# A change to a kernel

A Trainium2 kernel in Tile for eight cores. Each change is traced through the code before it is run; then its result is given, and at the end why.

## The inputs

From the reference program:

~~~python
kernel_name = 'mk_xattn_ffn_d1_seqx_r4_5bc9c3'
~~~

The reference program's inputs, by name, type and shape, before any split over the cores:

~~~text
x: bfloat16 [4, 512, 512]
ctx_2048: bfloat16 [4, 512, 512]
L0_ffn_W1: bfloat16 [2048, 512]
L0_ffn_W2: bfloat16 [512, 2048]
L0_ffn_W3: bfloat16 [2048, 512]
~~~

## The kernel

This version passes the check below.

~~~python
import ml_dtypes
import numpy as np
import concourse.bass as bass
from concourse import mybir
from concourse.libnrt import CoreAddress, get_dma_mask_from_physical, logical_to_physical_core_id
BF = mybir.dt.bfloat16
F32 = mybir.dt.float32
ALU = mybir.AluOpType
ACTF = mybir.ActivationFunctionType
AX = mybir.AxisListType
ENG = mybir.EngineType
GROUPS = [list(range(8))]
SPLIT = float(2**20 + 1)
SUBN = 1.5 * 2.0**14
def input_shard_spec():
    s = ("core_a", "core_b", "hbm")
    return {
        "x": (("core_a", "core_b"), "hbm", None),
        "ctx_2048": (("core_a", "core_b"), None, "hbm"),
        "L0_ffn_W1": (s, None),
        "L0_ffn_W3": (s, None),
        "L0_ffn_W2": (s, None),
    }
def _hadamard(n):
    i = np.arange(n)
    bits = np.array([[bin(a & b).count("1") & 1 for b in i] for a in i])
    return 1.0 - 2.0 * bits
def _constants():
    ident = np.eye(128)
    h128 = _hadamard(128)
    h16 = np.kron(np.eye(8), _hadamard(16))
    return np.concatenate([ident, h16, h128, np.ones((128, 128))], axis=1).astype(ml_dtypes.bfloat16)
def _route(arm, rank):
    phys = logical_to_physical_core_id(arm.logical - arm.logical % 8 + rank, arm.node_id_4)
    to = CoreAddress.from_physical(phys)
    return dict(pid=to.pnc, routing_id=to.rid, dma_engine_mask=get_dma_mask_from_physical(arm.pa.phys, phys))
def _arrivals(arm):
    base = arm.logical - arm.logical % 8
    total = 0
    for r in range(8):
        src = logical_to_physical_core_id(base + r, arm.node_id_4)
        total += bin(get_dma_mask_from_physical(src, arm.pa.phys)).count("1")
    return total
def kernel(tc, ins, outs):
    nc = tc.nc
    x, ctx = ins["x"], ins["ctx_2048"]
    w1, w3, w2 = ins["L0_ffn_W1"], ins["L0_ffn_W3"], ins["L0_ffn_W2"]
    out = outs[0]
    consts = nc.inline_tensor(_constants(), name="consts_bf")
    with (
        tc.sbuf_pool(name="sb", bufs=1) as sb,
        tc.sbuf_pool(name="wk", bufs=2) as wk,
        tc.sbuf_pool(name="hid", bufs=16) as hidp,
        tc.psum_pool(name="ptp", bufs=2) as ptp,
        tc.psum_pool(name="pmm", bufs=4) as pmm,
        tc.psum_pool(name="pac", bufs=1) as pac,
    ):
        ct = sb.tile([128, 4, 256], BF, name="ct")
        cv = ctx[0].rearrange("(n p) f -> p n f", p=128)
        nc.scalar.dma_start(out=ct[:, 0:2, :], in_=cv[:, 0:2, :])
        nc.sync.dma_start(out=ct[:, 2:4, :], in_=cv[:, 2:4, :])
        m = nc.sync.partition_id() % 2
        off = [nc.sync.snap(m * 256), nc.sync.snap(256 - m * 256)]
        xs = sb.tile([128, 2, 512], BF, name="xs")
        for h in range(2):
            nc.sync.dma_start(
                out=xs[:, :, h * 256 : h * 256 + 256],
                in_=x[0, :, bass.ds(off[h], 256)].rearrange("(t p) f -> p t f", p=128),
            )
        cb = sb.tile([128, 512], BF, name="cb")
        nc.scalar.dma_start(out=cb[:], in_=consts[:, :])
        ident, b16, h128, ones = (cb[:, i * 128 : i * 128 + 128] for i in range(4))
        wn = sb.tile([128, 2, 2, 512], BF, name="wn")
        for i, w in enumerate((w1, w3)):
            nc.scalar.dma_start(out=wn[:, :, i, :], in_=w[:, :].rearrange("(j p) f -> p j f", p=128))
        w2n = sb.tile([128, 8, 128], BF, name="w2n")
        nc.sync.dma_start(out=w2n[:], in_=w2[:, :].flatten().rearrange("(t p f) -> p t f", t=8, p=128))
        xt = sb.tile([128, 2, 512], BF, name="xt")
        nc.sync.dma_start(out=xt[:], in_=x[0].rearrange("(t p) f -> p t f", p=128))
        warm = sb.tile([128, 1], F32, name="warm")
        nc.vector.memset(warm[:], 0.0)
        warm2 = sb.tile([128, 1], F32, name="warm2")
        nc.scalar.activation(out=warm2[:], in_=warm[:], func=ACTF.Silu)
        mhalf = sb.tile([128, 1], F32, name="mhalf")
        nc.gpsimd.memset(mhalf[:], -0.5)
        wp = [[sb.tile([128, 4, 128], BF, name=f"wp{j}{i}") for i in range(2)] for j in range(2)]
        wall = [[sb.tile([128, 8, 4, 128], BF, name=f"wall{j}{i}") for i in range(2)] for j in range(2)]
        w2p = sb.tile([128, 16, 64], BF, name="w2p")
        w2all = sb.tile([128, 8, 16, 64], BF, name="w2all")
        wq = [sb.tile([128, 2, 512], BF, name=f"wq{i}") for i in range(2)]
        NP = 2
        PW = 512 // NP
        g0 = sb.tile([128, 8, 512], BF, name="g0")
        g1 = [sb.tile([128, 8, PW], BF, name=f"g1{i}") for i in range(NP)]
        with (
            tc.collective(
                replica_groups=GROUPS,
                shared_outs=[wall[j][i][:] for j in range(2) for i in range(2)]
                + [w2all[:], wq[1][:], g0[:]] + [g[:] for g in g1],
                sems=7 + NP,
            ) as cc,
            tc.manual_schedule(engines={ENG.PE, ENG.Activation, ENG.DVE, ENG.Pool}),
        ):
            sem_w, sem_w2, sem_q, sem_g0, sem_g1 = cc.sems[0:4], cc.sems[4], cc.sems[5], cc.sems[6], cc.sems[7:]
            def round_q(y, q, name, eng):
                d = wk.tile([128, 512], F32, name="d" + name)
                eng.scalar_tensor_tensor(out=d[:], in0=y, scalar=SPLIT, in1=y, op0=ALU.mult, op1=ALU.subtract)
                h = wk.tile([128, 512], BF, name="h" + name)
                eng.scalar_tensor_tensor(out=h[:], in0=y, scalar=SPLIT, in1=d[:], op0=ALU.mult, op1=ALU.subtract)
                eng.tensor_scalar(out=q, in0=h[:], scalar1=SUBN, scalar2=-SUBN, op0=ALU.add, op1=ALU.add)
            def ln_stats(src, name):
                st = wk.tile([128, 6], F32, name="st" + name)
                nc.vector.bn_stats(out=st[:], in_=src)
                return st
            def ln_small(st, name):
                mv = wk.tile([128, 2], F32, name="mv" + name)
                nc.vector.bn_aggr(out=mv[:], in_=st[:])
                ve = wk.tile([128, 1], F32, name="ve" + name)
                nc.vector.tensor_scalar_add(out=ve[:], in0=mv[:, 1:2], scalar1=1e-5)
                nm = wk.tile([128, 1], F32, name="nm" + name)
                nc.vector.tensor_scalar_mul(out=nm[:], in0=mv[:, 0:1], scalar1=-1.0)
                return nm, ve
            def ln_rs(ve, name):
                rs = wk.tile([128, 1], F32, name="rs" + name)
                nc.gpsimd.tensor_tensor(out=rs[:], in0=ve[:], in1=mhalf[:], op=ALU.pow)
                return rs
            cmx = sb.tile([128, 8], BF, name="cmx")
            def ctx_max(u):
                nc.vector.tensor_reduce(
                    out=cmx[:, 4 * u : 4 * u + 4],
                    in_=ct[:, 2 * u : 2 * u + 2, :].rearrange("p n (k f) -> p (n k) f", f=128),
                    axis=AX.X, op=ALU.max, apply_absolute_value=True,
                )
            def ctx_src(u):
                return ct[:, 2 * u : 2 * u + 2, :].rearrange("p n f -> p (n f)")
            cy = [sb.tile([128, 512], F32, name=f"cy{u}") for u in range(2)]
            cq = [sb.tile([128, 512], BF, name=f"cq{u}") for u in range(2)]
            def ctx_transpose(u):
                ps = ptp.tile([128, 4, 128], BF, name="ps_tp")
                for b in range(4):
                    nc.tensor.transpose(ps[:, b, :], cq[u][:, b * 128 : b * 128 + 128], ident)
                return ps
            def ctx_evict(u, ps, b, eng):
                n = 2 * u + b // 2
                o = wq[0][:, b % 2, n * 128 : n * 128 + 128]
                sc = cinv[:, 4 * u + b : 4 * u + b + 1]
                if eng is nc.scalar:
                    nc.scalar.activation(out=o, in_=ps[:, b, :], func=ACTF.Copy, scale=sc)
                else:
                    nc.vector.tensor_scalar_mul(out=o, in0=ps[:, b, :], scalar1=sc)
            xqT = [sb.tile([128, 4, 128], BF, name=f"xqT{t}") for t in range(2)]
            def x_center(t, nm, rs):
                xn = wk.tile([128, 512], F32, name="xn")
                nc.vector.tensor_scalar(
                    out=xn[:], in0=xs[:, t, :], scalar1=nm[:], scalar2=rs[:], op0=ALU.add, op1=ALU.mult
                )
                am = wk.tile([128, 4], F32, name="am")
                nc.vector.tensor_reduce(
                    out=am[:], in_=xn[:].rearrange("p (k f) -> p k f", f=128), axis=AX.X, op=ALU.max,
                    apply_absolute_value=True,
                )
                safe = wk.tile([128, 4], F32, name="safe")
                nc.vector.tensor_scalar_max(out=safe[:], in0=am[:], scalar1=1e-4)
                r = wk.tile([128, 4], F32, name="r")
                nc.vector.reciprocal(out=r[:], in_=safe[:])
                s = wk.tile([128, 4], F32, name="s")
                nc.vector.tensor_scalar_mul(out=s[:], in0=r[:], scalar1=448.0)
                inv = wk.tile([128, 4], F32, name="inv")
                nc.vector.tensor_scalar_mul(out=inv[:], in0=safe[:], scalar1=1.0 / 448.0)
                return xn, s, inv
            def x_scale(xn, s):
                y = wk.tile([128, 512], F32, name="y")
                for k in range(4):
                    ks = slice(k * 128, k * 128 + 128)
                    nc.scalar.activation(out=y[:, ks], in_=xn[:, ks], func=ACTF.Copy, scale=s[:, k : k + 1])
                return y
            def x_quant(y, inv):
                q = wk.tile([128, 512], BF, name="q")
                round_q(y[:], q[:], "x", nc.vector)
                dq = wk.tile([128, 512], BF, name="dq")
                for k in range(4):
                    ks = slice(k * 128, k * 128 + 128)
                    nc.vector.tensor_scalar_mul(out=dq[:, ks], in0=q[:, ks], scalar1=inv[:, k : k + 1])
                return dq
            def x_transpose(t, dq):
                ps = ptp.tile([128, 4, 128], BF, name="ps_tp")
                for k in range(4):
                    nc.tensor.transpose(ps[:, k, :], dq[:, k * 128 : k * 128 + 128], ident)
                nc.scalar.copy(out=xqT[t][:], in_=ps[:])
            def w_transpose(j, i):
                ps = pmm.tile([128, 4, 128], BF, name="mm")
                for k in range(4):
                    nc.tensor.transpose(ps[:, k, :], wn[:, j, i, k * 128 : (k + 1) * 128], ident)
                return ps
            def w_evict(j, i, ps):
                nc.scalar.copy(out=wp[j][i][:], in_=ps[:])
            def w_send(j, i):
                cc.remote_dma_broadcast_einops(
                    wall[j][i][:].rearrange("p r b c -> p r (b c)"), wp[j][i][:].rearrange("p b c -> p (b c)"),
                    remote_sem=sem_w[2 * j + i], repeat="R p f -> S p R f",
                )
            y2 = sb.tile([128, 8, 128], BF, name="y2")
            def w2_high(g):
                ps = pmm.tile([128, 4, 128], F32, name="mm")
                for t in range(4):
                    nc.tensor.matmul(ps[:, t, :], lhsT=w2n[:, g * 4 + t, :], rhs=b16, start=True, stop=True)
                nc.scalar.copy(out=y2[:, g * 4 : g * 4 + 4, :], in_=ps[:])
            def w2_low(g):
                ps = pmm.tile([128, 32, 16], F32, name="mm")
                nc.tensor.matmul(
                    ps[:].rearrange("p a b -> p (a b)"), lhsT=h128,
                    rhs=y2[:, g * 4 : g * 4 + 4, :].rearrange("p a b -> p (a b)"), start=True, stop=True,
                )
                nc.scalar.mul(
                    out=w2p[:, :, g * 32 : g * 32 + 32].rearrange("p h d -> p d h"), in_=ps[:],
                    mul=float(1.0 / np.sqrt(2048.0)),
                )
            px = [pac.tile([128, 512], F32, name=f"px{t}") for t in range(2)]
            x1nT = [sb.tile([128, 4, 128], BF, name=f"x1nT{t}") for t in range(2)]
            def x1_own(t):
                nc.tensor.matmul(px[t][:], lhsT=ident, rhs=xt[:, t, :], start=True, stop=False)
                for k in range(2):
                    nc.tensor.matmul(px[t][:], lhsT=xqT[t][:, k, :], rhs=wq[0][:, k, :], start=False, stop=False)
            def x1_peer(t):
                for k in range(2, 4):
                    nc.tensor.matmul(
                        px[t][:], lhsT=xqT[t][:, k, :], rhs=wq[1][:, k - 2, :], start=False, stop=(k == 3)
                    )
            def x1_norm(t):
                st = ln_stats(px[t][:], "b")
                nm, ve = ln_small(st, "b")
                rs = ln_rs(ve, "b")
                x1n = wk.tile([128, 512], BF, name="x1n")
                nc.vector.tensor_scalar(
                    out=x1n[:], in0=px[t][:], scalar1=nm[:], scalar2=rs[:], op0=ALU.add, op1=ALU.mult
                )
                return x1n
            def x1_transpose(t, x1n):
                pt = ptp.tile([128, 4, 128], BF, name="ps_tp")
                for k in range(4):
                    nc.tensor.transpose(pt[:, k, :], x1n[:, k * 128 : (k + 1) * 128], ident)
                nc.scalar.copy(out=x1nT[t][:, 0:2, :], in_=pt[:, 0:2, :])
                nc.vector.tensor_copy(out=x1nT[t][:, 2:4, :], in_=pt[:, 2:4, :])
            hid = {}
            def up(t, j, r2):
                ps = pmm.tile([128, 2, 2, 128], F32, name="mm")
                for i in range(2):
                    for c in range(2):
                        for k in range(4):
                            nc.tensor.matmul(
                                ps[:, i, c, :], lhsT=wall[j][i][:, 2 * r2 + c, k, :], rhs=x1nT[t][:, k, :],
                                start=(k == 0), stop=(k == 3),
                            )
                sg = wk.tile([128, 2, 128], BF, name="sg")
                nc.scalar.activation(out=sg[:], in_=ps[:, 0, :, :], func=ACTF.Silu)
                h = hidp.tile([128, 2, 128], BF, name="h")
                nc.vector.tensor_tensor(out=h[:], in0=ps[:, 1, :, :], in1=sg[:], op=ALU.mult)
                for c in range(2):
                    hid[t, 2 * (2 * r2 + c) + j] = h[:, c, :]
            order = [2 * r + j for j in range(2) for r in range(8)]
            def down(t, lo, w):
                for n, c in enumerate(order):
                    nc.tensor.matmul(
                        px[t][:, lo : lo + w], lhsT=hid[t, c],
                        rhs=w2all[:, lo // 64 : (lo + w) // 64, c, :], start=False, stop=(n == 15),
                        skip_group_check=True,
                    )
            ov = out[:, :, :].flatten().rearrange("(r t p d) -> t p r d", r=8, t=2, p=128)
            def gather(dst, src, sem, dram):
                for arm in tc.SwitchCoreId([ENG.Pool]):
                    cc.remote_dma(dst(arm.logical % 8), src, remote_sem=sem, **_route(arm, 0))
                for arm in tc.SwitchCoreId([ENG.Pool]):
                    if arm.logical % 8 == 0:
                        cc.wait_inc(sem, _arrivals(arm), acquire=[dst(slice(0, 8))])
                for arm in tc.SwitchCoreId([ENG.SP]):
                    if arm.logical % 8 == 0:
                        nc.sync.dma_start(out=dram, in_=dst(slice(0, 8)))
            ctx_max(0)
            ctx_max(1)
            pm = ptp.tile([8, 128], BF, name="ps_tp")
            nc.tensor.transpose(pm[:], cmx[:], ident)
            st0 = ln_stats(xs[:, 0, :], "a")
            cm8 = sb.tile([8, 1], F32, name="cm8")
            nc.vector.tensor_reduce(out=cm8[:], in_=pm[:], axis=AX.X, op=ALU.max)
            cdg = sb.tile([8, 8], BF, name="cdg")
            nc.vector.tensor_scalar_mul(out=cdg[:], in0=ident[0:8, 0:8], scalar1=cm8[:])
            pb = ptp.tile([128, 8], F32, name="ps_tp")
            nc.tensor.matmul(pb[:], lhsT=ones[0:8, :], rhs=cdg[:], start=True, stop=True)
            nm0, ve0 = ln_small(st0, "a")
            rs0 = ln_rs(ve0, "a")
            csafe = sb.tile([128, 8], F32, name="csafe")
            nc.vector.tensor_scalar_max(out=csafe[:], in0=pb[:], scalar1=1e-6)
            cr = sb.tile([128, 8], F32, name="cr")
            nc.vector.reciprocal(out=cr[:], in_=csafe[:])
            cs = sb.tile([128, 8], F32, name="cs")
            nc.vector.tensor_scalar_mul(out=cs[:], in0=cr[:], scalar1=448.0)
            cinv = sb.tile([128, 8], F32, name="cinv")
            nc.vector.tensor_scalar_mul(out=cinv[:], in0=csafe[:], scalar1=1.0 / 448.0)
            for b in range(4):
                bs = slice(b * 128, b * 128 + 128)
                nc.scalar.activation(out=cy[0][:, bs], in_=ctx_src(0)[:, bs], func=ACTF.Copy, scale=cs[:, b : b + 1])
            nc.gpsimd.tensor_tensor(
                out=cy[1][:].rearrange("p (b f) -> p b f", f=128),
                in0=ctx_src(1).rearrange("p (b f) -> p b f", f=128),
                in1=cs[:, 4:8].unsqueeze(2).to_broadcast([128, 4, 128]), op=ALU.mult,
            )
            pw = [[w_transpose(j, i) for i in range(2)] for j in range(2)]
            xn0, s0, inv0 = x_center(0, nm0, rs0)
            w_evict(0, 0, pw[0][0])
            y0 = x_scale(xn0, s0)
            w_evict(0, 1, pw[0][1])
            round_q(cy[0][:], cq[0][:], "c", nc.vector)
            round_q(cy[1][:], cq[1][:], "c", nc.vector)
            w_send(0, 0)
            pc0 = ctx_transpose(0)
            pc1 = ctx_transpose(1)
            for b in range(4):
                ctx_evict(0, pc0, b, nc.scalar)
            for b in range(4):
                ctx_evict(1, pc1, b, nc.scalar if b < 2 else nc.vector)
            for arm in tc.SwitchCoreId([ENG.Pool]):
                cc.remote_dma(wq[1][:], wq[0][:], remote_sem=sem_q, **_route(arm, (arm.logical % 8) ^ 1))
            w_send(0, 1)
            dq0 = x_quant(y0, inv0)
            x_transpose(0, dq0)
            w_evict(1, 0, pw[1][0])
            w_evict(1, 1, pw[1][1])
            w_send(1, 0)
            w_send(1, 1)
            st1 = ln_stats(xs[:, 1, :], "a")
            nm1, ve1 = ln_small(st1, "a")
            rs1 = ln_rs(ve1, "a")
            xn1, s1, inv1 = x_center(1, nm1, rs1)
            for g in range(2):
                w2_high(g)
            x1_own(0)
            cc.wait_inc(sem_q, 16, acquire=[wq[1][:]])
            x1_peer(0)
            for g in range(2):
                w2_low(g)
            x1n0 = x1_norm(0)
            cc.remote_dma_broadcast_einops(
                w2all[:].rearrange("p r a b -> p r (a b)"), w2p[:].rearrange("p a b -> p (a b)"),
                remote_sem=sem_w2, repeat="R p f -> S p R f",
            )
            for j in range(2):
                for i in range(2):
                    cc.wait_inc(sem_w[2 * j + i], 16, acquire=[wall[j][i][:]])
            cc.wait_inc(sem_w2, 16, acquire=[w2all[:]])
            x1_transpose(0, x1n0)
            y1 = x_scale(xn1, s1)
            dq1 = x_quant(y1, inv1)
            up(0, 0, 0)
            up(0, 0, 1)
            x_transpose(1, dq1)
            up(0, 0, 2)
            x1_own(1)
            x1_peer(1)
            up(0, 0, 3)
            x1n1 = x1_norm(1)
            up(0, 1, 0)
            up(0, 1, 1)
            x1_transpose(1, x1n1)
            up(0, 1, 2)
            up(0, 1, 3)
            for r2 in range(4):
                up(1, 0, r2)
            for r2 in range(4):
                up(1, 1, r2)
            down(0, 0, 512)
            o0 = sb.tile([128, 512], BF, name="o0")
            nc.vector.tensor_copy(out=o0[:], in_=px[0][:])
            gather(lambda r: g0[:, r, :], o0[:], sem_g0, ov[0])
            for pc in range(NP):
                down(1, pc * PW, PW)
                o1 = sb.tile([128, PW], BF, name=f"o1{pc}")
                nc.vector.tensor_copy(out=o1[:], in_=px[1][:, pc * PW : pc * PW + PW])
                gather(lambda r, pc=pc: g1[pc][:, r, :], o1[:], sem_g1[pc], ov[1][:, :, pc * PW : pc * PW + PW])
~~~

## The check

Each version is built for the chip and then run in the instruction-level simulator with its race detector on. The run must end, and the outputs must be finite and agree with the reference within bounds. A version can fail by a data race, a semaphore race, a deadlock, NaN or inf, wrong values, a read of memory that it has not written, or a refusal by the build. The simulator fills memory that was never written with NaN and refuses most reads of bytes that still belong to an earlier tile. Tile gives a tile its slot at its first write; tiles of one tag take their slots in the order in which the code first writes them, while other ready work may be reordered; a deadlock over slots is found when the kernel is built.

## Change 1, to the kernel above

~~~diff
--- before.py
+++ after.py
@@ -59,24 +59,17 @@
         cv = ctx[0].rearrange("(n p) f -> p n f", p=128)
         nc.scalar.dma_start(out=ct[:, 0:2, :], in_=cv[:, 0:2, :])
         nc.sync.dma_start(out=ct[:, 2:4, :], in_=cv[:, 2:4, :])
-        m = nc.sync.partition_id() % 2
-        off = [nc.sync.snap(m * 256), nc.sync.snap(256 - m * 256)]
-        xs = sb.tile([128, 2, 512], BF, name="xs")
-        for h in range(2):
-            nc.sync.dma_start(
-                out=xs[:, :, h * 256 : h * 256 + 256],
-                in_=x[0, :, bass.ds(off[h], 256)].rearrange("(t p) f -> p t f", p=128),
-            )
         cb = sb.tile([128, 512], BF, name="cb")
         nc.scalar.dma_start(out=cb[:], in_=consts[:, :])
         ident, b16, h128, ones = (cb[:, i * 128 : i * 128 + 128] for i in range(4))
+        xt = [sb.tile([128, 512], BF, name=f"xt{t}") for t in range(2)]
+        nc.sync.dma_start(out=xt[0][:], in_=x[0, 0:128, :])
         wn = sb.tile([128, 2, 2, 512], BF, name="wn")
         for i, w in enumerate((w1, w3)):
             nc.scalar.dma_start(out=wn[:, :, i, :], in_=w[:, :].rearrange("(j p) f -> p j f", p=128))
+        nc.sync.dma_start(out=xt[1][:], in_=x[0, 128:256, :])
         w2n = sb.tile([128, 8, 128], BF, name="w2n")
         nc.sync.dma_start(out=w2n[:], in_=w2[:, :].flatten().rearrange("(t p f) -> p t f", t=8, p=128))
-        xt = sb.tile([128, 2, 512], BF, name="xt")
-        nc.sync.dma_start(out=xt[:], in_=x[0].rearrange("(t p) f -> p t f", p=128))
         warm = sb.tile([128, 1], F32, name="warm")
         nc.vector.memset(warm[:], 0.0)
         warm2 = sb.tile([128, 1], F32, name="warm2")
@@ -87,7 +80,8 @@
         wall = [[sb.tile([128, 8, 4, 128], BF, name=f"wall{j}{i}") for i in range(2)] for j in range(2)]
         w2p = sb.tile([128, 16, 64], BF, name="w2p")
         w2all = sb.tile([128, 8, 16, 64], BF, name="w2all")
-        wq = [sb.tile([128, 2, 512], BF, name=f"wq{i}") for i in range(2)]
+        wqo = sb.tile([128, 2, 512], BF, name="wqo")
+        wqa = sb.tile([128, 4, 512], BF, name="wqa")
         NP = 2
         PW = 512 // NP
         g0 = sb.tile([128, 8, 512], BF, name="g0")
@@ -96,7 +90,7 @@
             tc.collective(
                 replica_groups=GROUPS,
                 shared_outs=[wall[j][i][:] for j in range(2) for i in range(2)]
-                + [w2all[:], wq[1][:], g0[:]] + [g[:] for g in g1],
+                + [w2all[:], wqa[:], g0[:]] + [g[:] for g in g1],
                 sems=7 + NP,
             ) as cc,
             tc.manual_schedule(engines={ENG.PE, ENG.Activation, ENG.DVE, ENG.Pool}),
@@ -142,7 +136,7 @@
                 return ps
             def ctx_evict(u, ps, b, eng):
                 n = 2 * u + b // 2
-                o = wq[0][:, b % 2, n * 128 : n * 128 + 128]
+                o = wqo[:, b % 2, n * 128 : n * 128 + 128]
                 sc = cinv[:, 4 * u + b : 4 * u + b + 1]
                 if eng is nc.scalar:
                     nc.scalar.activation(out=o, in_=ps[:, b, :], func=ACTF.Copy, scale=sc)
@@ -152,7 +146,7 @@
             def x_center(t, nm, rs):
                 xn = wk.tile([128, 512], F32, name="xn")
                 nc.vector.tensor_scalar(
-                    out=xn[:], in0=xs[:, t, :], scalar1=nm[:], scalar2=rs[:], op0=ALU.add, op1=ALU.mult
+                    out=xn[:], in0=xt[t][:], scalar1=nm[:], scalar2=rs[:], op0=ALU.add, op1=ALU.mult
                 )
                 am = wk.tile([128, 4], F32, name="am")
                 nc.vector.tensor_reduce(
@@ -217,15 +211,10 @@
                 )
             px = [pac.tile([128, 512], F32, name=f"px{t}") for t in range(2)]
             x1nT = [sb.tile([128, 4, 128], BF, name=f"x1nT{t}") for t in range(2)]
-            def x1_own(t):
-                nc.tensor.matmul(px[t][:], lhsT=ident, rhs=xt[:, t, :], start=True, stop=False)
-                for k in range(2):
-                    nc.tensor.matmul(px[t][:], lhsT=xqT[t][:, k, :], rhs=wq[0][:, k, :], start=False, stop=False)
-            def x1_peer(t):
-                for k in range(2, 4):
-                    nc.tensor.matmul(
-                        px[t][:], lhsT=xqT[t][:, k, :], rhs=wq[1][:, k - 2, :], start=False, stop=(k == 3)
-                    )
+            def x1_mm(t):
+                nc.tensor.matmul(px[t][:], lhsT=ident, rhs=xt[t][:], start=True, stop=False)
+                for k in range(4):
+                    nc.tensor.matmul(px[t][:], lhsT=xqT[t][:, k, :], rhs=wqa[:, k, :], start=False, stop=(k == 3))
             def x1_norm(t):
                 st = ln_stats(px[t][:], "b")
                 nm, ve = ln_small(st, "b")
@@ -279,7 +268,7 @@
             ctx_max(1)
             pm = ptp.tile([8, 128], BF, name="ps_tp")
             nc.tensor.transpose(pm[:], cmx[:], ident)
-            st0 = ln_stats(xs[:, 0, :], "a")
+            st0 = ln_stats(xt[0][:], "a")
             cm8 = sb.tile([8, 1], F32, name="cm8")
             nc.vector.tensor_reduce(out=cm8[:], in_=pm[:], axis=AX.X, op=ALU.max)
             cdg = sb.tile([8, 8], BF, name="cdg")
@@ -309,36 +298,42 @@
             w_evict(0, 0, pw[0][0])
             y0 = x_scale(xn0, s0)
             w_evict(0, 1, pw[0][1])
+            st1 = ln_stats(xt[1][:], "a")
             round_q(cy[0][:], cq[0][:], "c", nc.vector)
-            round_q(cy[1][:], cq[1][:], "c", nc.vector)
             w_send(0, 0)
+            round_q(cy[1][:], cq[1][:], "p", nc.gpsimd)
+            nm1, ve1 = ln_small(st1, "a")
+            rs1 = ln_rs(ve1, "a")
             pc0 = ctx_transpose(0)
-            pc1 = ctx_transpose(1)
             for b in range(4):
                 ctx_evict(0, pc0, b, nc.scalar)
+            dq0 = x_quant(y0, inv0)
+            x_transpose(0, dq0)
+            pc1 = ctx_transpose(1)
             for b in range(4):
                 ctx_evict(1, pc1, b, nc.scalar if b < 2 else nc.vector)
             for arm in tc.SwitchCoreId([ENG.Pool]):
-                cc.remote_dma(wq[1][:], wq[0][:], remote_sem=sem_q, **_route(arm, (arm.logical % 8) ^ 1))
+                rank = arm.logical % 8
+                half = rank % 2
+                cc.remote_dma(wqa[:, 2 * half : 2 * half + 2, :], wqo[:], remote_sem=sem_q, **_route(arm, rank ^ 1))
+                cc.remote_dma(wqa[:, 2 * half : 2 * half + 2, :], wqo[:], remote_sem=sem_q, **_route(arm, rank))
             w_send(0, 1)
-            dq0 = x_quant(y0, inv0)
-            x_transpose(0, dq0)
             w_evict(1, 0, pw[1][0])
+            w_send(1, 0)
             w_evict(1, 1, pw[1][1])
-            w_send(1, 0)
             w_send(1, 1)
-            st1 = ln_stats(xs[:, 1, :], "a")
-            nm1, ve1 = ln_small(st1, "a")
-            rs1 = ln_rs(ve1, "a")
             xn1, s1, inv1 = x_center(1, nm1, rs1)
+            y1 = x_scale(xn1, s1)
+            cc.wait_inc(sem_q, 32, acquire=[wqa[:]])
+            x1_mm(0)
             for g in range(2):
                 w2_high(g)
-            x1_own(0)
-            cc.wait_inc(sem_q, 16, acquire=[wq[1][:]])
-            x1_peer(0)
             for g in range(2):
                 w2_low(g)
             x1n0 = x1_norm(0)
+            dq1 = x_quant(y1, inv1)
+            x1_transpose(0, x1n0)
+            x_transpose(1, dq1)
             cc.remote_dma_broadcast_einops(
                 w2all[:].rearrange("p r a b -> p r (a b)"), w2p[:].rearrange("p a b -> p (a b)"),
                 remote_sem=sem_w2, repeat="R p f -> S p R f",
@@ -347,17 +342,12 @@
                 for i in range(2):
                     cc.wait_inc(sem_w[2 * j + i], 16, acquire=[wall[j][i][:]])
             cc.wait_inc(sem_w2, 16, acquire=[w2all[:]])
-            x1_transpose(0, x1n0)
-            y1 = x_scale(xn1, s1)
-            dq1 = x_quant(y1, inv1)
             up(0, 0, 0)
             up(0, 0, 1)
-            x_transpose(1, dq1)
+            x1_mm(1)
             up(0, 0, 2)
-            x1_own(1)
-            x1_peer(1)
+            x1n1 = x1_norm(1)
             up(0, 0, 3)
-            x1n1 = x1_norm(1)
             up(0, 1, 0)
             up(0, 1, 1)
             x1_transpose(1, x1n1)
@@ -365,12 +355,12 @@
             up(0, 1, 3)
             for r2 in range(4):
                 up(1, 0, r2)
-            for r2 in range(4):
-                up(1, 1, r2)
             down(0, 0, 512)
             o0 = sb.tile([128, 512], BF, name="o0")
             nc.vector.tensor_copy(out=o0[:], in_=px[0][:])
             gather(lambda r: g0[:, r, :], o0[:], sem_g0, ov[0])
+            for r2 in range(4):
+                up(1, 1, r2)
             for pc in range(NP):
                 down(1, pc * PW, PW)
                 o1 = sb.tile([128, PW], BF, name=f"o1{pc}")
~~~

### Trace

1. The diff, in order.
   - Hunk 1 drops `m`, `off` and `xs`, and splits `xt` into `xt0` and `xt1`, [128,512] each, on the sync queue.
   - Hunk 2 replaces `wq[0]`/`wq[1]` by `wqo` [128,2,512] and `wqa` [128,4,512].
   - Hunk 3 puts `wqa` in `shared_outs`.
   - Hunk 4 makes `ctx_evict` write `wqo`.
   - Hunk 5 makes `x_center` read `xt[t]`.
   - Hunk 6 merges `x1_own` and `x1_peer` into `x1_mm`, which reads `wqa[:, k, :]`.
   - Hunk 7 takes `st0` from `xt[0]`.
   - Hunk 8 moves the t=1 statistics up, gives the second `round_q` to GpSimd with tags `dp`/`hp`, reorders the `ps_tp` users, adds a send to self and waits for 32 on `sem_q`.
   - Hunk 9 moves `x1_mm(1)` and `x1_norm(1)`.
   - Hunk 10 puts `down(0, 0, 512)` and its gather before `up(1, 1, r2)`.

2. Does any read of a removed name remain? `xs` was read in `st0`, `st1` and `x_center`; all now read `xt[t][:]`. `off` and `m` served only the `xs` loads. `wq` was used in `shared_outs`, `ctx_evict`, the send, `x1_*` and the `acquire=` of the `sem_q` `wait_inc`; each is rewritten. `xt[:, t, :]` became `xt[t][:]`. Both `xt` tiles are written whole, from rows 0:128 and 128:256 of `x[0]`. No unwritten name is left.

3. Is the feature order still right? Before, `xs` put the core's own half first: k=0,1 met `wq[0]`, k=2,3 met the peer's. Now `xn` is in natural order, so k=0,1 is features 0..255 and k=2,3 is 256..511. `ctx_2048` is split on its feature axis by "hbm", and the old code took the half as `partition_id() % 2`. Rank 4: `half` 0, `wqo` holds features 0..255, sent to `wqa[:, 0:2, :]` on ranks 5 and 4. Rank 5: `half` 1, sent to `wqa[:, 2:4, :]` on ranks 4 and 5. Both cores end with natural order, matching `xqT[t][:, k, :]`. Layer norm over 512 columns does not depend on order beyond rounding, and the four 128-column groups are the same sets. Values hold.

4. Is `wqo` full before it is sent? `ctx_evict(u, ps, b, eng)` writes block `b % 2`, columns `n*128`, with n = 2u + b//2. u=0 gives n=0,0,1,1; u=1 gives n=2,2,3,3; the blocks alternate 0,1. All eight cells are written, and both evictions stand before the send in program order, so the tracked dependency covers the read.

5. Can two writes into `wqa` on one core meet? On rank 4 the self send lands in 0:2 and rank 5's in 2:4. They are disjoint. No other instruction writes `wqa`, and the reads stand after `wait_inc(..., acquire=[wqa[:]])`. Closed by the slices.

6. Does `sem_q` reach 32, and can it be met early? The peer's send was waited for as 16 in the passing code, so that route gives 16. The self route uses `get_dma_mask_from_physical(phys, phys)`; its bit count is not printed. `_arrivals` already includes such a self term for rank 0 but sums it without showing it. If it is 16, as for the neighbouring core, 16 + 16 = 32 and nothing else increments `sem_q`; a single wait for the full total cannot be met by a subset. If fewer, the wait never ends. The Trainium skill does not say how many engines a core uses towards itself; a completion counts the participating engines, up to 16. Nothing printed shows a shortfall, but this remains the open number.

7. Can the wait cycle across cores? On Pool, the two sends and `w_send(0,1)`, `(1,0)`, `(1,1)` precede the wait in program order. The peer's send depends on its own context path only. Rank 4 waits for rank 5's send and the reverse, and both sends precede both waits. No cycle.

8. Is `round_q` legal on GpSimd? Its operands are `cy[1]`, `dp`, `hp` and `cq[1]`, all in SBUF, so the rule that GpSimd cannot reach PSUM is kept. `cy[1]` is written by the Pool multiply just before; each instruction covers all 128 partitions from the same start, so a core reads its own 16. The two-step arithmetic needs fp32 rounding between operations. The Trainium skill describes the ordinary elementwise path there as fp32, so y*SPLIT and the SUBN add would round as on VectorE. The tags `dp` and `hp` are new and used once; their growth is about 6 KiB, with `xs` gone. Space is not near a limit.

9. Do the `ps_tp` slots (2) stall in the new order? Users: pm, pb, pc0, x-transpose 0, pc1, x1-transpose 0, x-transpose 1, x1-transpose 1.
   - pc0 needs pm, read by `cm8` earlier.
   - x-transpose 0 needs pb, read by `csafe` earlier.
   - pc1 needs pc0, whose four ScalarE evictions stand before it.
   - x1-transpose 0 needs x-transpose 0, copied by ScalarE earlier; x-transpose 1 needs pc1, evicted.
   - The last needs x1-transpose 0, copied by ScalarE and VectorE.
   Every releaser precedes its waiter.

10. The `mm` tag (4 slots): the four `w_transpose` tiles fill it. `w2_high(0)` and `(1)` need `pw[0][0]` and `pw[0][1]`, evicted. `w2_low(0)` and `(1)` need `pw[1][0]` and `pw[1][1]`, whose evictions precede them on ScalarE. ScalarE reaches `y1 = x_scale(xn1, s1)` first; that needs `x_center(1)` on VectorE, which needs `rs1` from Pool, issued after the GpSimd `round_q` and before the sends. No ring.

11. The `wk` tags with two buffers: `sta`, `xn`, `s`, `inv`, `y`, `q` and `dq` are each used twice, so bringing t=1 forward recycles nothing. `dc` and `hc` are now used once.

12. Does `down(0)` ahead of `up(1,1)` disturb anything? It reads `hid[0, c]` for all 16 c, filled by the eight `up(0, ...)` calls. `hidp` has 16 buffers and 16 tiles `h` in all. It accumulates onto `px[0]` with `start=False`; `x1_mm(0)` began that bank with `start=True` over 512 columns, so the written bits are set. `x1_mm(1)` clears only `px[1]`'s bank. `x1_norm(0)`'s reads of `px[0]` come earlier and are tracked. The moved gather waits on Pool, which `up(1,1)` does not use; all cores send before rank 0's wait.

13. Weighing: tracked dependencies close the buffers, slots and banks. The riskiest new access is `wqa[:, k, :]` in `x1_mm`, closed by `cc.wait_inc(sem_q, 32, acquire=[wqa[:]])`, provided the self route counts 16. The second risk is the builder's acceptance of the fused operation on GpSimd. Neither is shown to fail, so the forecast is that the version passes, with a hang as the likeliest alternative.

Verdict before the run: it passes the check (chance of passing: 77 in 100).

### Result

The version was refused by the build.

~~~text
ValueError: I-245: Engine Pool is invalid for TensorScalarPtr instruction. Must be DVE. A scalar_tensor_tensor runs only on the Vector engine (DVE), and the compiler refuses the program. Use nc.vector.scalar_tensor_tensor
~~~

## Trying a fix

The message (I-245) says that a `scalar_tensor_tensor`, built as a TensorScalarPtr instruction, runs only on the Vector engine and was given to Pool. `round_q` issues two of them through its argument `eng`, for `d` and for `h`. The line that the change set to `round_q(cy[1][:], cq[1][:], "p", nc.gpsimd)` passes GpSimd there; the calls for `cy[0]` and in `x_quant` pass `nc.vector`. Step 8 checked memories and rounding, not which engine takes the instruction. A repair has to issue both fused operations on VectorE. The call is the place to mend: splitting them into unfused Pool instructions would add further instruction forms that no printed line uses on Pool. No other printed line sends a `scalar_tensor_tensor` to GpSimd.

~~~diff
--- before.py
+++ after.py
@@ -302,5 +302,5 @@
             round_q(cy[0][:], cq[0][:], "c", nc.vector)
             w_send(0, 0)
-            round_q(cy[1][:], cq[1][:], "p", nc.gpsimd)
+            round_q(cy[1][:], cq[1][:], "c", nc.vector)
             nm1, ve1 = ln_small(st1, "a")
             rs1 = ln_rs(ve1, "a")
~~~

Both fused operations now run on VectorE, as in the passing kernel, and `cq[1]` gets the same arithmetic. Tags `dc` and `hc` are used twice over two buffers, so no slot is recycled, and `dp` and `hp` vanish. VectorE finishes `cq[1]` before `dq0`, and nothing before it waits on a later transpose. The remaining risk is what the build refusal hid: the self route on `sem_q` must count 16 for the total of 32. That risk is small. Chance of passing: 85 in 100.

The patched version passed the check.

The run confirms that the build accepts the program with `round_q(cy[1][:], cq[1][:], "c", nc.vector)` and that it passes the check; it was not run on a chip. The patch cures the fault for the check but gives up this rounding on Pool. "A repair has to issue both fused operations on VectorE" is too strict: splitting them inside `round_q` was another possible place. "Instruction forms that no printed line uses on Pool" is false: subtractions would be `tensor_tensor`, as in `ln_rs`, and the failing call already gives Pool `tensor_scalar`.

## Why change 1 failed

The deciding rule is that Pool cannot run a `scalar_tensor_tensor`; it comes from the build's message, and the operands' memory has no part in it. Before the change the argument `nc.vector`, given by every call of `round_q`, protected the two lines that begin `eng.scalar_tensor_tensor(`. With that argument restored for `cy[1]`, no second fault showed.

On a chip. The build refuses this version, so no program exists and nothing reaches a chip.

The trace in hindsight. Step 8 failed. It asked "Is `round_q` legal on GpSimd?" and answered with operand memory, core ownership and fp32 arithmetic, and did not ask whether the operation itself exists on Pool. Step 13 named "the builder's acceptance of the fused operation on GpSimd" as a risk, yet left it open and forecast a pass. The kernel before the change hinted at it: every Pool compute call there is a `memset` or a `tensor_tensor`, and `scalar_tensor_tensor` was only ever called with `nc.vector`. The VectorE page lists `scalar_tensor_tensor` among the instructions whose SBUF start partitions are compared, but `tensor_tensor`, which Pool also runs, stands in the same list, so it does not settle the engine.

Step 8's "about 6 KiB" of growth is right for the new tags of the failing version: two buffers of 2,048 and 1,024 bytes make 6,144. The patched version no longer has these tags, and it uses `dc` and `hc` twice, where step 11 counted one use.

Step 6 left the self route's count open; the patched version keeps the self send and the wait for 32, so 32 held in that run. Step 7 treats `wait_inc` as a Pool wait; by default it executes nothing, and later accesses of `wqa` wait. Its sentence that the peer's send depends "on its own context path only" is also false: on Pool that send stands behind `w_send(0, 0)` and `rs1` as well, which wait for weight and `x` data of the same core. Its conclusion stands. Step 12 makes the same mistake with "The moved gather waits on Pool": that `wait_inc` holds later accesses of `g0`, such as the DMA to `out` on the sync queue, and its conclusion stands too. Step 10 says that `rs1` is issued "before the sends", but `w_send(0, 0)` stands ahead of it; no ring follows from that, since `w_evict(0, 0, pw[0][0])` comes earlier still.

To carry over. When a change hands a helper another engine as its argument, expand the helper and check each operation's name against what that engine can run, besides the memory of its operands; here `scalar_tensor_tensor` is for DVE only.
